# A change to a kernel

A Trainium2 kernel in Tile for eight cores. Each change is traced through the code before it is run; then its result is given, and at the end why.

## The inputs

From the reference program:

~~~python
kernel_name = 'mk_audio_tower_d1_tok_audfeat256_r4_b8ccdb'
~~~

The reference program's inputs, by name, type and shape, before any split over the cores:

~~~text
x: bfloat16 [128, 375, 64]
L0_tok_A_log: bfloat16 [3, 64, 64]
L0_tok_D: bfloat16 [3, 64]
L0_tok_W_dbc: bfloat16 [3, 129, 64]
L0_tok_W_dt: bfloat16 [3, 64, 1]
L0_tok_b_dt: bfloat16 [3, 64]
L0_attn_Wqkv: bfloat16 [192, 64]
L0_attn_bqkv: bfloat16 [192]
L0_attn_Wproj: bfloat16 [64, 64]
L0_attn_bproj: bfloat16 [64]
L0_attn_temperature: bfloat16 [1, 8, 1, 1]
L0_ffn_router_w1: bfloat16 [64, 32]
L0_ffn_router_b1: bfloat16 [32]
L0_ffn_router_w2: bfloat16 [32, 6]
L0_ffn_router_b2: bfloat16 [6]
L0_ffn_expert_w1: bfloat16 [6, 64, 64]
L0_ffn_expert_b1: bfloat16 [6, 64]
L0_ffn_expert_w2: bfloat16 [6, 64, 64]
L0_ffn_expert_b2: bfloat16 [6, 64]
L0_ffn_expert_w3: bfloat16 [6, 64, 64]
L0_ffn_expert_b3: bfloat16 [6, 64]
~~~

## The kernel

This version passes the check below. Parts that the changes do not touch are left out, as marked.

~~~python
import math
import concourse.bass as bass
import concourse.tile as tile
from concourse import mybir
BF = mybir.dt.bfloat16
F32 = mybir.dt.float32
AF = mybir.ActivationFunctionType
ALU = mybir.AluOpType
AX = mybir.AxisListType
NB = 16
E = 64
N = 64
TC = 32
STREAMS = ((0, 6), (6, 12), (12, 16))
NATS = ((0, 0, 128), (0, 128, 128), (0, 256, 118), (1, 0, 128), (1, 128, 58), (2, 0, 64), (2, 64, 29))
NEXT = {0: (3, 0), 1: (3, 64), 2: (4, 0), 3: (5, 0), 4: (6, 0)}
def input_shard_spec():
    return {"x": (("core_a", "core_b", "hbm"), None, None)}
def kernel(tc, ins, outs):
    nc = tc.nc
    out = outs[0]
    x = ins["x"]
    nc.scalar.preload_act_table_set("natural_log_exp_and_others")
    with tc.sbuf_pool(name="const", bufs=1) as cp, tc.tile_pool(
        name="dram", bufs=1, space=bass.MemoryType.DRAM
    ) as dp:
        ident = cp.tile([128, 128], BF, name="ident")
# ... lines 28 to 32 left out
        halfid = cp.tile([128, 128], BF, name="halfid")
        nc.gpsimd.tensor_scalar(halfid[:], ident[:], 0.5, None, op0=ALU.mult)
        sel2 = cp.tile([128, 2, 2, 128], BF, name="sel2")
        nc.gpsimd.memset(sel2[:], 0.0)
        pm = cp.tile([128, 64], BF, name="pm")
# ... lines 38 to 47 left out
        row0 = cp.tile([128, 128], BF, name="row0")
        nc.gpsimd.memset(row0[:], 0.0)
        nc.gpsimd.memset(row0[0:1, :], 1.0)
        ones_row = cp.tile([1, 128], BF, name="ones_row")
# ... lines 52 to 55 left out
        for i in range(2):
            xn_ = cp.tile([128, NB * E], F32, name=f"xn{i}")
# ... lines 58 to 66 left out
        ):
            spare = [0]
            def pt(k, shape=(128, 512), dt=F32):
                if k == 0 and "go" not in spare:
                    spare[0] += 1
                    return psh.tile(list(shape), dt, name=f"h{spare[0] % 3}")
                return psp.tile(list(shape), dt, name="pp")
            def wload(l):
                al = tp.tile([64, 64], BF, name="al")
                wn = tp.tile([128, 2, 64], BF, name="wn")
                rows = tp.tile([1, 4, 64], BF, name="rows")
                bd = cp.tile([128, 2, 64], BF, name=f"bdt{l}")
                nc.gpsimd.memset(bd[:], 0.0)
                for d in range(2):
                    nc.sync.dma_start(out=rows[:, d, :], in_=ins["L0_tok_W_dbc"][l, 0:1, :])
                nc.sync.dma_start(out=rows[:, 2, :], in_=ins["L0_tok_W_dt"][l].rearrange("e r -> r e"))
                for d in range(2):
                    nc.sync.dma_start(out=bd[0:1, d, :], in_=ins["L0_tok_b_dt"][l:l + 1, :])
                for d in range(2):
                    nc.sync.dma_start(out=wn[:, d, :], in_=ins["L0_tok_W_dbc"][l, 1:129, :])
                nc.sync.dma_start(out=al[:], in_=ins["L0_tok_A_log"][l])
                bdt.append(bd)
                db = cp.tile([128, 64], BF, name=f"dbc{l}")
                nc.sync.dma_start(out=db[:], in_=ins["L0_tok_D"][l, :].partition_broadcast(128))
                dbc.append(db)
                return al, wn, rows
            def weights(l, tiles):
                al, wn, rows = tiles
                wm = cp.tile([128, 3, 128], BF, name=f"wmov{l}")
                nc.gpsimd.memset(wm[:], 0.0)
                wc = cp.tile([128, 2, 2, 64], BF, name=f"wcd{l}")
                nc.gpsimd.memset(wc[:], 0.0)
                wl = cp.tile([128, 128], BF, name=f"wlo{l}")
                nc.gpsimd.memset(wl[:], 0.0)
                for _ in range(8):
                    yield
                zo = pt(l)
                nc.tensor.matmul(zo[:, 0:64], lhsT=rows[:, 0:2, :].rearrange("p a b -> p (a b)"),
                                 rhs=rows[:, 2, :], start=True, stop=True)
                for d in range(2):
                    h = slice(d * 64, (d + 1) * 64)
                    nc.scalar.copy(wm[h, 0, h], zo[h, 0:64])
                    nc.vector.tensor_tensor(wl[h, h], zo[h, 0:64], wm[h, 0, h], op=ALU.subtract)
                for _ in range(6):
                    yield
                aps = pt(l)
                for e2 in range(2):
                    nc.tensor.matmul(
                        aps[e2 * 64:(e2 + 1) * 64, 0:32],
                        lhsT=al[e2 * 32:(e2 + 1) * 32, :],
                        rhs=ident[e2 * 32:(e2 + 1) * 32, e2 * 32:(e2 + 1) * 32],
                        start=True, stop=True,
                    )
                a_ = cp.tile([128, 32], F32, name=f"asc{l}")
                nc.scalar.activation(a_[:], aps[:, 0:32], AF.Exp)
                nc.gpsimd.tensor_scalar(a_[:], a_[:], -1.0, None, op0=ALU.mult)
                asc.append(a_)
                for _ in range(6):
                    yield
                wt = pt(l, [128, 1024], BF)
                nc.tensor.transpose(wt[:, 0:128], wn[:].rearrange("p d e -> p (d e)"), ident[:])
                wts = tp.tile([128, 128], BF, name="wts")
                nc.scalar.copy(wts[:], wt[:, 0:128])
                for d in range(2):
                    h = slice(d * 64, (d + 1) * 64)
                    nc.gpsimd.tensor_copy(wm[h, 1, h], wts[h, 0:64])
                    nc.gpsimd.tensor_copy(wm[h, 2, h], wts[h, 64:128])
                    nc.gpsimd.tensor_copy(wc[h, d], wts[h, 64:128].unsqueeze(1).to_broadcast([64, 2, 64]))
                wmov.append(wm)
                wlo.append(wl)
                wcd.append(wc)
                yield
# ... lines 139 to 145 left out
            xT = bp.tile([128, 8, 128], BF, name="xT")
            ysb = bp.tile([128, 32, 64], BF, name="ysb")
# ... lines 148 to 150 left out
            def padded():
                for i in range(2):
                    w = bp.tile([128, TC, 128], BF, name=f"wb{i}")
                    nc.vector.memset(w[:], 0.0)
                    wb.append(w)
                for i in range(2):
                    m = bp.tile([128, TC // 4, 512], BF, name=f"mt{i}")
                    nc.vector.memset(m[:], 0.0)
                    mt.append(m)
                for i in range(2):
                    c = bp.tile([128, 128, 4, 4, 2], BF, name=f"cb{i}")
                    nc.gpsimd.memset(c[:], 0.0)
                    cb.append(c)
            def zero_fill():
                for i in range(3):
                    ud = dp.tile([2, TC, 16, 512], BF, name=f"useg{i}")
                    nc.sync.dma_start(
                        out=ud[:].rearrange("e t b c -> (e t b c)").rearrange("(r p f) -> p r f", p=128, f=TC * 64),
                        in_=ysb[:].rearrange("p a b -> p (a b)").unsqueeze(1).to_broadcast([128, 2, 2048]),
                    )
                    useg.append(ud)
            def load_x(k):
                l, t0, T = NATS[k]
                nc.sync.dma_start(out=rows16(k % 2)[:T], in_=x[:, t0:t0 + T, :].rearrange("b t e -> t b e"))
            def prep(k, gap=6):
                l, t0, T = NATS[k]
                r = state[k]
                if l == 0:
                    xn = xb = rows16(k % 2)
                else:
                    xn = rows32(k % 2)
                    xb_ = tp.tile([128, NB, E], BF, name="dl")
# ... lines 183 to 195 left out
                dl = tp.tile([128, NB, E], BF, name="dl")
                ds = dp.tile([2, T, 16, 32], BF, name=f"ds{k}")
                zf_ = tp.tile([128, 2, 512], F32, name="zs")
# ... lines 199 to 215 left out
                def neg_abs(hb):
                    sp[hb] = tp.tile([128, 512], F32, name=f"sp{hb}")
                    if k == 0 or k >= 4:
                        nc.vector.scalar_tensor_tensor(sp[hb][:], zs[hb], -1.0, zs[hb], op0=ALU.mult, op1=ALU.min)
                    else:
                        nc.gpsimd.tensor_scalar(sp[hb][:], zs[hb], 0.0, -2.0, op0=ALU.max, op1=ALU.mult)
                        nc.gpsimd.tensor_tensor(sp[hb][:], sp[hb][:], zs[hb], op=ALU.add)
                        nc.gpsimd.tensor_scalar(zs[hb], zs[hb], 0.0, None, op0=ALU.max)
                def log1p(hb):
                    nc.scalar.activation(sp[hb][:], sp[hb][:], AF.Exp)
                    nc.scalar.activation(sp[hb][:], sp[hb][:], AF.Ln, bias=1.0)
                def fin(hb):
                    dst = dl[:, hb * 8:hb * 8 + 8, :].rearrange("t b e -> t (b e)")
                    if k == 0 or k >= 4:
                        nc.vector.scalar_tensor_tensor(dst, zs[hb], 0.0, sp[hb][:], op0=ALU.max, op1=ALU.add)
                    else:
                        nc.gpsimd.tensor_tensor(dst, zs[hb], sp[hb][:], op=ALU.add)
                bt = tp.tile([128, NB, N], BF, name="bt")
                ct = tp.tile([128, NB, N], BF, name="ct")
                def bcproj(j, dst, hb):
                    z = pt(k, [128, 4, 128])
                    for i in range(4):
                        nc.tensor.matmul(z[:, i, :], lhsT=xT[:, hb * 4 + i, :], rhs=wmov[l][:, j, :],
                                         start=(i == 0), stop=(i == 3))
                        yield
                    nc.scalar.copy(
                        dst[:, hb * 8:hb * 8 + 8, :].rearrange("t b e -> t (b e)"),
                        z[:].rearrange("t a b -> t (a b)"),
                    )
                    for _ in range(gap):
                        yield
# ... lines 247 to 278 left out
                u = tp.tile([128, NB, E], BF, name="u", bufs=2)
# ... lines 280 to 288 left out
                bs = dp.tile([T, 16, 64], BF, name=f"bs{k}")
# ... lines 290 to 313 left out
                cbs = tp.tile([128, NB, 32], F32, name="sp0")
# ... lines 315 to 322 left out
                gf = tp.tile([128, NB, E], F32, name="zs")
# ... lines 324 to 326 left out
                g2 = tp.tile([128, 2, NB, E], BF, name="g2", bufs=2)
# ... lines 328 to 332 left out
            def load_a(j, lo=0, hi=TC, piece=8):
                k, s0, n = achunks[j]
                if j not in abufs:
                    ab = bp.tile([128, TC, 16, 32], BF, name="ab", bufs=3)
                    abufs[j] = ab
                ab = abufs[j]
                n = min(n, hi)
                ds = state[k]["ds"]
                for o in range(lo, n, piece):
                    m = min(piece, n - o)
                    for e2 in range(2):
                        nc.sync.dma_start(
                            out=ab[e2 * 64:(e2 + 1) * 64, o:o + m].rearrange("p t b g -> p (t b g)"),
                            in_=ds[e2, s0 + o:s0 + o + m].rearrange("t b g -> (t b g)").partition_broadcast(64),
                        )
            def decay(j, g, lo, hi):
                ab = abufs[j]
                l = NATS[achunks[j][0]][0]
                nc.scalar.activation(ab[:, lo:hi, :, g], ab[:, lo:hi, :, g], AF.Exp, scale=asc[l][:, g:g + 1])
            def load_u(j):
                k, s0, n = achunks[j]
                r = state[k]
                ud, m, w = useg[j % 3], mt[j % 2], wb[j % 2]
                for e2 in range(2):
                    dst = ud[e2, 0:n]
                    nc.sync.dma_start(
                        out=bass.AP(dst.tensor, dst.offset, [[8192, n], [544, 16], [1, 32]]),
                        in_=r["u"][s0:s0 + n, :, e2 * 32:(e2 + 1) * 32],
                    )
                bs = r["bs"]
                for e2 in range(2):
                    h = slice(e2 * 64, (e2 + 1) * 64)
                    for t4 in range(4):
                        row = e2 * 64 + t4 * 16
                        nb = (n - t4 + 3) // 4
                        src = bs[s0 + t4]
                        nc.sync.dma_start(
                            out=w[row:row + 16, t4:t4 + 4 * (nb - 1) + 1:4, h],
                            in_=bass.AP(src.tensor, src.offset, [[64, 16], [4096, nb], [1, 64]]),
                        )
                nf, rem = n // 4, n % 4
                for e2 in range(2):
                    src = ud[e2, 0]
                    nc.sync.dma_start(
                        out=m[e2 * 64:e2 * 64 + 64, 0:nf, :],
                        in_=bass.AP(src.tensor, src.offset, [[512, 64], [4 * 8192, nf], [1, 512]]),
                    )
                    if rem:
                        src = ud[e2, nf * 4]
                        nc.sync.dma_start(
                            out=m[e2 * 64:e2 * 64 + rem * 16, nf, :],
                            in_=bass.AP(src.tensor, src.offset, [[512, rem * 16], [1, 512]]),
                        )
                ubufs[j] = (m, w)
            side = []
            def advance(cnt):
                for _ in range(cnt):
                    while side:
                        try:
                            next(side[0])
                            break
                        except StopIteration:
                            side.pop(0)
            def drain(g=None):
                while side:
                    if g is not None and g():
                        return
                    advance(1)
            ypend = []
            yst = {"hold": 0}
            def emit_y():
                k, tt, p, q = ypend.pop(0)
                l, t0, T = NATS[k]
                r = state[k]
                pool2 = l < 2
                slot = tt // 2 if pool2 else tt
                T2 = T // 2 if pool2 else T
                opens = slot % 16 == 0 and q == 0 and (not pool2 or tt % 2 == 0)
                closes = q == 3 and (not pool2 or tt % 2 == 1) and (slot % 16 == 15 or slot == T2 - 1)
                if opens:
                    r["y"] = psy.tile([128, 16, 4, 8], F32, name="yp")
                nc.tensor.matmul(
                    r["y"][:, slot % 16, q, :],
                    lhsT=p[:, 4 * q:4 * q + 4, :].rearrange("p b g -> p (b g)"),
                    rhs=r["cb"][:, tt, q, :, :].rearrange("p a b -> p (a b)"),
                    start=opens, stop=closes, skip_group_check=True,
                )
                if closes:
                    sl = slot // 16 * 16
                    ns = slot - sl + 1
                    nc.scalar.copy(
                        ysb[:, :, sl:sl + ns].rearrange("p c s -> p s c"),
                        r["y"][:, 0:ns].rearrange("p s q c -> p s (q c)"),
                    )
                    yst["hold"] = 9
                    if slot == T2 - 1:
                        r["ydone"] = True
                return closes
            def pump_y():
                if yst["hold"] > 0:
                    yst["hold"] -= 1
                    return
                cnt = 2 if len(ypend) > 6 else 1
                for _ in range(cnt):
                    if ypend and emit_y():
                        return
            hcur = {}
            def step(j, i):
                k, s0, n = achunks[j]
                l, t0, T = NATS[k]
                tt = s0 + i
                ab = abufs[j]
                m, w = ubufs[j]
                first = t0 + tt == 0
                p = tp.tile([128, 16, 32], BF, name="p", bufs=6)
                if first:
                    nc.gpsimd.memset(p[:], 0.0)
                for si, (b0, b1) in enumerate(STREAMS):
                    W = (b1 - b0) * 32
                    hn = psh.tile([128, 512], F32, name=f"h{si}")
                    nc.tensor.matmul(
                        hn[:, 0:W], lhsT=w[:, i, :], rhs=m[:, i // 4, b0 * 32:b1 * 32],
                        start=True, stop=first,
                    )
                    if not first:
                        pf = p[:, b0:b1, :].rearrange("p b g -> p (b g)")
                        nc.vector.tensor_tensor(
                            pf, ab[:, i, b0:b1, :].rearrange("p b g -> p (b g)"),
                            hcur[si][:, 0:W], op=ALU.mult,
                        )
                        nc.tensor.matmul(hn[:, 0:W], lhsT=ident[:], rhs=pf, start=False, stop=True)
                    hcur[si] = hn
                    for q in ((0,), (1, 2), (3,))[si]:
                        ypend.append((k, tt, p, q))
                    pump_y()
                    advance(2 if k >= 4 else 1)
            def yout(k):
                l, t0, T = NATS[k]
                r = state[k]
                while "ydone" not in r:
                    yield
                for _ in range(6):
                    yield
                pool2 = l < 2
                T2 = T // 2 if pool2 else T
                if pool2:
                    nk, base = NEXT[k]
                    dst = rows32(nk % 2)[base:base + T2]
                else:
                    dst = rows32(1)[t0:t0 + T2]
                z = psp.tile([128, 16, 32], F32, name="pp")
                for b in range(16):
                    nc.tensor.matmul(
                        z[:, b, :], lhsT=ysb[:, 2 * b:2 * b + 2, :].rearrange("p e s -> p (e s)"),
                        rhs=(halfid if pool2 else ident)[:, b % 4 * 32:b % 4 * 32 + 32],
                        start=(b == 0), stop=False, skip_group_check=True,
                    )
                    if b % 2:
                        yield
                for e2 in range(2):
                    for lo in range(2):
                        nc.tensor.matmul(
                            z[:].rearrange("t b e -> t (b e)"), lhsT=sel2[:, 0 if pool2 else 1, e2, :],
                            rhs=r["g"][:, lo, :, e2 * 32:e2 * 32 + 32],
                            start=False, stop=(e2 == 1 and lo == 1), skip_group_check=True,
                        )
                        yield
                for e2 in range(2):
                    nc.scalar.copy(dst[:, :, e2 * 32:e2 * 32 + 32], z[e2 * 64:e2 * 64 + T2])
                for _ in range(6):
                    yield
                r["out"] = True
            def tw_gen():
                for r in tail_weights(nc, ins, cp, pt, ident, tw):
                    yield
# ... lines 508 to 511 left out
            with order:
                load_x(0)
                w0 = wload(0)
                load_x(1)
                zero_fill()
                w1 = wload(1)
                padded()
                side.append(prep(0, 0))
                drain(lambda: "xT" in state[0])
                for _ in weights(0, w0):
                    pass
                drain(lambda: "ds" in state[0])
                load_a(0, 0, 16)
                drain(lambda: "ready" in state[0])
                spare.append("go")
                load_u(0)
                load_a(0, 16, 32)
                for lo in (0, 16):
                    for g in range(32):
                        decay(0, g, lo, lo + 16)
                load_a(1)
                def later(cnt):
                    for _ in range(cnt):
                        yield
                side.append(later(48))
                side.append(prep(1))
                side.append(weights(1, w1))
                need = {2: 0, 3: 1, 4: 2, 5: 3, 6: 4}
                have_u = {0}
                since = {1: (-1, 0)}
                last = len(achunks) - 1
                for j, (k, s0, n) in enumerate(achunks):
                    if j == 5:
                        side.append(tw_gen())
                    if j == 2:
                        load_x(2)
                        w2 = wload(2)
                        side.append(weights(2, w2))
                    gexp = 0
                    for i in range(n):
                        for jj in (j + 1, j + 2):
                            if jj > last:
                                continue
                            r = state[achunks[jj][0]]
                            if jj == j + 1 and jj not in have_u and "ready" in r:
                                load_u(jj)
                                have_u.add(jj)
                            if jj not in abufs and "ds" in r:
                                load_a(jj)
                                since[jj] = (j, i)
                        if j + 1 in abufs:
                            if since[j + 1][0] < j or i >= since[j + 1][1] + 6:
                                todo = 32 - gexp
                                for g in range(gexp, gexp + -(-todo // (n - i))):
                                    decay(j + 1, g, 0, achunks[j + 1][2])
                                    gexp += 1
                        step(j, i)
                    if j < last:
                        r = state[achunks[j + 1][0]]
                        if j + 1 not in abufs:
                            drain(lambda: "ds" in r)
                            load_a(j + 1)
                        for g in range(gexp, 32):
                            decay(j + 1, g, 0, achunks[j + 1][2])
                        if j + 1 not in have_u:
                            drain(lambda: "ready" in r)
                            load_u(j + 1)
                            have_u.add(j + 1)
                    if j == lastof[k]:
                        side.append(yout(k))
                        for kk, kd in need.items():
                            if kd == k:
                                side.append(prep(kk, 6 if kk < 5 else 8))
                while ypend:
                    emit_y()
                drain()
        tail(tc, nc, ins, out, ident, row0, rows32(1), tw)
def tail_weights(nc, ins, wp, pt, ident, w):
    G = lambda k: ins["L0_ffn_" + k][:]
    def tile_(name, shape, dt=BF, zero=True):
        t = wp.tile(shape, dt, name=name)
        if zero:
            nc.gpsimd.memset(t[:], 0.0)
        w[name] = t
        return t
# ... lines 597 to 605 left out
    r6 = wp.tile([1, 6], BF, name="r6")
    tempb = wp.tile([128, 8], BF, name="tempb")
# ... lines 608 to 612 left out
        ("wr2", G("router_w2").rearrange("d (o h) -> d o h", o=1), 32, 6, 1),
    )
    big = [tile_(name, [128, n, 2, cols]) for name, src, rows, cols, n in specs]
    for _ in range(60):
        yield
    for t, (name, src, rows, cols, n) in zip(big, specs):
        for d in range(2):
            nc.sync.dma_start(out=t[d * rows:(d + 1) * rows, :, d, :], in_=src)
        for _ in range(8):
# ... lines 622 to 627 left out
        for _ in range(8):
# ... lines 629 to 643 left out
    for _ in range(24):
# ... lines 645 to 657 left out
    for _ in range(8):
# ... lines 659 to 661 left out
def tail(tc, nc, ins, out, ident, row0, hfin, w):
    T = 93
    scale = float(8.0) ** 0.25
    with tc.sbuf_pool(name="tt", bufs=1) as tp:
        mine = tp.tile([128, 16, 64], BF, name="mine")
        nc.gpsimd.memset(mine[:], 0.0)
        v1 = tp.tile([128, 16, 8, 9], BF, name="v1")
        nc.gpsimd.memset(v1[:], 1.0)
        kz = tp.tile([128, 2, 8, T], BF, name="kz")
        nc.gpsimd.memset(kz[:], 0.0)
        gT = tp.tile([128, 8, T], BF, name="gT")
        nc.gpsimd.memset(gT[:], 0.0)
        h2 = tp.tile([128, 16, 64], F32, name="h2")
        hm = tp.tile([128, 8], BF, name="hm")
# ... lines 676 to 682 left out
        hmf = tp.tile([128, 8, 93], BF, name="hmf")
        nc.gpsimd.tensor_copy(hmf[:], hm[:].unsqueeze(2).to_broadcast([128, 8, 93]))
        c8 = tp.tile([128, 128], BF, name="c8")
        nc.gpsimd.memset(c8[:], 8.0)
        identf = tp.tile([128, 128], F32, name="identf")
        nc.gpsimd.tensor_copy(identf[:], ident[:])
        wr1f = tp.tile([128, 64], F32, name="wr1f")
        nc.gpsimd.tensor_copy(wr1f[:], w["wr1"][:, 0].rearrange("p a b -> p (a b)"))
        wr2f = tp.tile([128, 12], F32, name="wr2f")
        nc.gpsimd.tensor_copy(wr2f[:], w["wr2"][:, 0].rearrange("p a b -> p (a b)"))
        sel = tp.tile([128, 6, 2, 64], BF, name="sel")
# ... lines 694 to 698 left out
        o = tp.tile([128, 16, 64], BF, name="o")
        def layernorm(src, nm, hb, dt=BF):
            st = tp.tile([128, 4, 8], F32, name=f"st{nm}", bufs=2)
            bc = lambda a: a.unsqueeze(2).to_broadcast([T, 8, 64])
            nc.vector.tensor_reduce(st[0:T, 0], src, axis=AX.X, op=ALU.add)
            nc.vector.tensor_scalar(st[0:T, 1], st[0:T, 0], -1.0 / 64, None, op0=ALU.mult)
            xc = tp.tile([128, 8, 64], F32, name=f"xc{nm}", bufs=2)
            eng = nc.vector if hb == 0 else nc.gpsimd
            eng.tensor_tensor(xc[0:T], src, bc(st[0:T, 1]), op=ALU.add)
            sq = tp.tile([128, 8, 64], F32, name=f"sq{nm}", bufs=2)
            nc.scalar.activation(sq[0:T], xc[0:T], AF.Square, scale=0.125)
            nc.vector.tensor_reduce(st[0:T, 2], sq[0:T], axis=AX.X, op=ALU.add)
            nc.scalar.activation(st[0:T, 2], st[0:T, 2], AF.Ln, bias=w["root8"][0:T, 1:2])
            nc.scalar.activation(st[0:T, 3], st[0:T, 2], AF.Exp, scale=-0.5)
            xn = tp.tile([128, 8, 64], dt, name=f"xn{nm}", bufs=2)
            nc.vector.tensor_tensor(xn[0:T], xc[0:T], bc(st[0:T, 3]), op=ALU.mult)
            return xn
        def transpose4(pool, src_fn, evict):
            ps = pool.tile([128, 4, 128], BF, name="a")
            for b in range(4):
                nc.tensor.transpose(ps[:, b, 0:T], src_fn(b), ident[0:T, 0:T])
            evict(ps)
        def pairs(t, b):
            return t[0:T, 2 * b:2 * b + 2, :].rearrange("t b e -> t (b e)")
        with tc.psum_pool(name="tps", bufs=2) as pp:
            for hb in range(2):
                bs = slice(hb * 8, hb * 8 + 8)
                xn = layernorm(hfin[0:T, bs], "a", hb)
                xnT = tp.tile([128, 4, T], BF, name="xnT", bufs=2)
                transpose4(pp, lambda b: pairs(xn, b), lambda ps: nc.scalar.copy(xnT[:], ps[:, :, 0:T]))
                qk = tp.tile([128, 2, 8, 8, 8], F32, name="qk", bufs=2)
                sq2 = tp.tile([128, 2, 8, 8, 8], F32, name="sq2", bufs=2)
                for b in range(4):
                    ps = pp.tile([128, 2, 192], F32, name="a")
# ... lines 733 to 737 left out
                    bb = slice(2 * b, 2 * b + 2)
                    nc.vector.tensor_copy(qk[0:T, :, bb].rearrange("t a b h d -> t b a (h d)"), qkp)
                    nc.scalar.activation(sq2[0:T, :, bb].rearrange("t a b h d -> t b a (h d)"), qkp, AF.Square)
                    nc.vector.tensor_copy(v1[0:T, hb * 8 + 2 * b:hb * 8 + 2 * b + 2, :, 1:9],
                                   ps[0:T, :, 128:192].rearrange("t b (h d) -> t b h d", h=8))
                ss = tp.tile([128, 2, 8, 8], F32, name="ss", bufs=2)
                qkn = tp.tile([128, 2, 8, 8, 8], BF, name="qkn", bufs=2)
                for a in (1, 0):
                    nc.vector.tensor_reduce(ss[0:T, a].rearrange("t b h -> t (b h)"),
                                            sq2[0:T, a].rearrange("t b h d -> t (b h) d"), axis=AX.X, op=ALU.add)
                    floor = 1e-24 if a == 1 else 1e-24 / (scale * scale)
                    nc.vector.tensor_scalar(ss[0:T, a], ss[0:T, a], floor, None, op0=ALU.max)
                    nc.scalar.activation(ss[0:T, a], ss[0:T, a], AF.Ln, scale=float(2 ** 30))
                    nc.scalar.activation(ss[0:T, a], ss[0:T, a], AF.Exp, scale=-0.5, bias=w["root8"][0:T, 2:3])
                    if a == 0:
                        nc.gpsimd.tensor_tensor(ss[0:T, a], ss[0:T, a],
                                                w["temp"][0:T].unsqueeze(1).to_broadcast([T, 8, 8]), op=ALU.mult)
                    eng = nc.vector if a == 1 else nc.gpsimd
                    eng.tensor_tensor(qkn[0:T, a], qk[0:T, a],
                                      ss[0:T, a].unsqueeze(3).to_broadcast([T, 8, 8, 8]), op=ALU.mult)
                qT = tp.tile([128, 4, T], BF, name="qT", bufs=2)
                def kput(ps):
                    for d in range(2):
                        h = slice(d * 64, d * 64 + 64)
                        nc.scalar.copy(kz[h, d, hb * 4:hb * 4 + 4, :], ps[h, :, 0:T])
                flat = lambda a: qkn[0:T, a].rearrange("t b h d -> t b (h d)")
                transpose4(pp, lambda b: flat(1)[:, 2 * b:2 * b + 2, :].rearrange("t b e -> t (b e)"), kput)
                transpose4(pp, lambda b: flat(0)[:, 2 * b:2 * b + 2, :].rearrange("t b e -> t (b e)"),
                           lambda ps: nc.scalar.copy(qT[:], ps[:, :, 0:T]))
                for b in range(4):
                    qm = tp.tile([128, 8, T], BF, name="qm", bufs=3)
                    nc.vector.tensor_tensor(qm[:], qT[:, b, :].unsqueeze(1).to_broadcast([128, 8, T]), hmf[:], op=ALU.mult)
                    for d in range(2):
                        bb = hb * 8 + 2 * b + d
                        sps = pp.tile([128, 2, 512], F32, name="s")
# ... lines 773 to 775 left out
                        wt = tp.tile([128, 2, 4, T], BF, name="w", bufs=4)
                        wv = wt[0:T].rearrange("m i h n -> m i (h n)")
                        nc.scalar.activation(wv, sps[0:T, :, 0:4 * T], AF.Square, bias=w["root8"][0:T, 0:1])
                        if bb % 4 == 0:
                            av = pp.tile([128, 4, 8, 9], F32, name="b")
# ... lines 781 to 783 left out
                        if bb % 4 == 3:
# ... lines 785 to 787 left out
                            rc = tp.tile([128, 4, 8], F32, name="rc", bufs=2)
                            nc.vector.reciprocal(rc[0:T], av[0:T, :, :, 0])
                            nc.vector.tensor_tensor(
                                o[0:T, bb - 3:bb + 1].rearrange("t b (h d) -> t b h d", h=8), av[0:T, :, :, 1:9],
                                rc[0:T].unsqueeze(3).to_broadcast([T, 4, 8, 8]), op=ALU.mult)
                oT = tp.tile([128, 4, T], BF, name="oT", bufs=2)
                transpose4(pp, lambda b: pairs(o, hb * 4 + b), lambda ps: nc.scalar.copy(oT[:], ps[:, :, 0:T]))
                ps = pp.tile([128, 4, 128], F32, name="a")
                for i in range(4):
                    nc.tensor.matmul(ps[0:T, i], lhsT=oT[:, i, :], rhs=w["wpj"][:].rearrange("p a b -> p (a b)"), start=(i == 0), stop=False)
                    nc.tensor.matmul(ps[0:T, i], lhsT=row0[:, 0:T], rhs=w["brow"][:, 384:512], start=False, stop=(i == 3))
                nc.vector.tensor_tensor(h2[0:T, bs].rearrange("t b e -> t (b e)"),
                                        ps[0:T].rearrange("t a b -> t (a b)"),
                                        hfin[0:T, bs].rearrange("t b e -> t (b e)"), op=ALU.add)
        with tc.psum_pool(name="fps", bufs=1) as pp:
            every = [tp.tile([128, 8, 512], BF, name=f"every{i}") for i in range(2)]
            for hb in range(2):
                bs = slice(hb * 8, hb * 8 + 8)
                xn = layernorm(h2[0:T, bs], "b", hb, F32)
                yT = tp.tile([128, 4, T], BF, name="yT", bufs=2)
                psT = pp.tile([128, 4, 128], F32, name="a", bufs=2)
                for b in range(4):
                    nc.tensor.transpose(psT[:, b, 0:T], pairs(xn, b), identf[0:T, 0:T])
                nc.scalar.copy(yT[:], psT[:, :, 0:T])
                yTf = tp.tile([128, 4, T], F32, name="yTf", bufs=2)
                nc.vector.tensor_copy(yTf[:], psT[:, :, 0:T])
                yf = yT[:].rearrange("p b t -> p (b t)")
                NC_ = 4 * T
                def wide(lhsT, rhs):
                    ps = pp.tile([128, 512], F32, name="s", bufs=4)
                    nc.tensor.matmul(ps[:, 0:NC_], lhsT=lhsT, rhs=rhs, start=True, stop=True)
                    return ps
                rh = tp.tile([128, NC_], F32, name="rh", bufs=2)
                nc.gpsimd.memset(rh[64:128], 0.0)
                rps = pp.tile([128, 512], F32, name="s", bufs=4)
                nc.tensor.matmul(rps[0:64, 0:NC_], lhsT=wr1f[:], rhs=yTf[:].rearrange("p b t -> p (b t)"), start=True, stop=True)
                nc.scalar.activation(rh[0:64], rps[0:64, 0:NC_], AF.Relu, bias=w["bcf"][0:64, 12:13])
                lps = pp.tile([128, 4, 12], F32, name="a", bufs=2)
                for b in range(4):
                    nc.tensor.matmul(lps[0:T, b], lhsT=rh[:, b * T:(b + 1) * T], rhs=wr2f[:],
                                     start=(b == 0), stop=False, skip_group_check=True)
                nc.tensor.matmul(lps[0:T].rearrange("t a b -> t (a b)"), lhsT=row0[:, 0:T], rhs=w["rb2"][:, 0:8].rearrange("p a b -> p (a b)"),
                                 start=False, stop=True, skip_group_check=True)
                sm3 = lambda nm: tp.tile([128, 8, 6], F32, name=nm, bufs=2)
                sm2 = lambda nm: tp.tile([128, 8], F32, name=nm, bufs=2)
                bc = lambda a: a[0:T].unsqueeze(2).to_broadcast([T, 8, 6])
                lgs = lps[0:T].rearrange("t a (b e) -> t (a b) e", b=2)
                V = nc.vector
# ... lines 836 to 858 left out
                w1g = sm2("w1g")
                V.tensor_scalar(w1g[0:T], ex[0:T], 1.0, None, op0=ALU.add)
                V.reciprocal(w1g[0:T], w1g[0:T])
                V.tensor_tensor(ex[0:T], ex[0:T], w1g[0:T], op=ALU.mult)
                V.tensor_tensor(k1[0:T], k1[0:T], bc(w1g), op=ALU.mult)
                V.tensor_tensor(k2[0:T], k2[0:T], bc(ex), op=ALU.mult)
                gt = tp.tile([128, 8, 6], BF, name="gt", bufs=2)
                V.tensor_tensor(gt[0:T], k1[0:T], k2[0:T], op=ALU.add)
                gps = pp.tile([128, 4, 128], BF, name="a", bufs=2)
                for b in range(4):
# ... lines 869 to 871 left out
                fo = pp.tile([128, 4, 128], F32, name="fo", bufs=2)
# ... lines 873 to 875 left out
                for e in range(6):
                    ps = wide(w["w1"][:, e].rearrange("p a b -> p (a b)"), yf)
                    h1 = tp.tile([128, NC_], BF, name="h1", bufs=4)
# ... lines 879 to 883 left out
                    hh = tp.tile([128, NC_], BF, name="hh", bufs=6)
                    nc.scalar.activation(hh[:], ps[:, 0:NC_], AF.Relu, bias=w["bcf"][:, 6 + e:7 + e])
                    ps = wide(sel[:, e].rearrange("p a b -> p (a b)"), gTf)
                    hg = tp.tile([128, NC_], BF, name="hg", bufs=3)
                    nc.vector.tensor_tensor(hg[:], ps[:, 0:NC_], hh[:], op=ALU.mult)
                    for b in range(4):
                        nc.tensor.matmul(fo[0:T, b], lhsT=hg[:, b * T:(b + 1) * T], rhs=w["w3"][:, e].rearrange("p a b -> p (a b)"),
                                         start=False, stop=(e == 5 and b == 3), skip_group_check=True)
                nc.vector.tensor_tensor(mine[0:T, bs].rearrange("t b e -> t (b e)"), fo[0:T].rearrange("t a b -> t (a b)"),
                                        h2[0:T, bs].rearrange("t b e -> t (b e)"), op=ALU.add)
                part = mine[:, bs].rearrange("t b e -> t (b e)")
                with tc.collective(replica_groups=[list(range(8))], shared_outs=[every[hb][:]], sems=1) as cc:
                    (recv,) = cc.sems
                    cc.remote_dma_broadcast_einops(every[hb][:], part, remote_sem=recv, repeat="R p f -> S p R f")
# ... lines 898 to 901 left out
                        out=out[r * 16 + hb * 8:r * 16 + hb * 8 + 8].rearrange("b t e -> t b e"),
                        in_=every[hb][0:T, r].rearrange("t (b e) -> t b e", b=8),
                    )
~~~

## The check

Each version is built for the chip and then run in the instruction-level simulator with its race detector on. The run must end, and the outputs must be finite and agree with the reference within bounds. A version can fail by a data race, a semaphore race, a deadlock, NaN or inf, wrong values, a read of memory that it has not written, or a refusal by the build. The simulator fills memory that was never written with NaN and refuses most reads of bytes that still belong to an earlier tile. Tile gives a tile its slot at its first write; tiles of one tag take their slots in the order in which the code first writes them, while other ready work may be reordered; a deadlock over slots is found when the kernel is built.

## Change 1, to the kernel above

~~~diff
--- before.py
+++ after.py
@@ -76,7 +76,7 @@
                 wn = tp.tile([128, 2, 64], BF, name="wn")
                 rows = tp.tile([1, 4, 64], BF, name="rows")
                 bd = cp.tile([128, 2, 64], BF, name=f"bdt{l}")
-                nc.gpsimd.memset(bd[:], 0.0)
+                (nc.vector if l == 0 else nc.gpsimd).memset(bd[:], 0.0)
                 for d in range(2):
                     nc.sync.dma_start(out=rows[:, d, :], in_=ins["L0_tok_W_dbc"][l, 0:1, :])
                 nc.sync.dma_start(out=rows[:, 2, :], in_=ins["L0_tok_W_dt"][l].rearrange("e r -> r e"))
@@ -161,8 +161,8 @@
                     c = bp.tile([128, 128, 4, 4, 2], BF, name=f"cb{i}")
                     nc.gpsimd.memset(c[:], 0.0)
                     cb.append(c)
-            def zero_fill():
-                for i in range(3):
+            def zero_fill(*which):
+                for i in which:
                     ud = dp.tile([2, TC, 16, 512], BF, name=f"useg{i}")
                     nc.sync.dma_start(
                         out=ud[:].rearrange("e t b c -> (e t b c)").rearrange("(r p f) -> p r f", p=128, f=TC * 64),
@@ -172,7 +172,7 @@
             def load_x(k):
                 l, t0, T = NATS[k]
                 nc.sync.dma_start(out=rows16(k % 2)[:T], in_=x[:, t0:t0 + T, :].rearrange("b t e -> t b e"))
-            def prep(k, gap=6):
+            def prep(k, gap=4):
                 l, t0, T = NATS[k]
                 r = state[k]
                 if l == 0:
@@ -385,19 +385,28 @@
                         )
                 ubufs[j] = (m, w)
             side = []
-            def advance(cnt):
-                for _ in range(cnt):
-                    while side:
-                        try:
-                            next(side[0])
-                            break
-                        except StopIteration:
-                            side.pop(0)
+            credit = [0.0]
+            def advance():
+                if not side:
+                    credit[0] = 0.0
+                    return
+                credit[0] += side[0][1]()
+                while credit[0] >= 1.0 and side:
+                    credit[0] -= 1.0
+                    try:
+                        next(side[0][0])
+                    except StopIteration:
+                        side.pop(0)
             def drain(g=None):
                 while side:
                     if g is not None and g():
                         return
-                    advance(1)
+                    try:
+                        next(side[0][0])
+                    except StopIteration:
+                        side.pop(0)
+            def add(gen, rate=0.5):
+                side.append((gen, rate if callable(rate) else (lambda: rate)))
             ypend = []
             yst = {"hold": 0}
             def emit_y():
@@ -465,7 +474,7 @@
                     for q in ((0,), (1, 2), (3,))[si]:
                         ypend.append((k, tt, p, q))
                     pump_y()
-                    advance(2 if k >= 4 else 1)
+                    advance()
             def yout(k):
                 l, t0, T = NATS[k]
                 r = state[k]
@@ -513,10 +522,9 @@
                 load_x(0)
                 w0 = wload(0)
                 load_x(1)
-                zero_fill()
-                w1 = wload(1)
+                zero_fill(0)
                 padded()
-                side.append(prep(0, 0))
+                add(prep(0, 0))
                 drain(lambda: "xT" in state[0])
                 for _ in weights(0, w0):
                     pass
@@ -526,28 +534,31 @@
                 spare.append("go")
                 load_u(0)
                 load_a(0, 16, 32)
+                zero_fill(1, 2)
                 for lo in (0, 16):
                     for g in range(32):
                         decay(0, g, lo, lo + 16)
                 load_a(1)
+                w1 = wload(1)
                 def later(cnt):
                     for _ in range(cnt):
                         yield
-                side.append(later(48))
-                side.append(prep(1))
-                side.append(weights(1, w1))
+                def weights2():
+                    w2 = wload(2)
+                    yield from later(16)
+                    yield from weights(2, w2)
+                add(later(44))
+                add(prep(1))
+                add(weights(1, w1), 1)
                 need = {2: 0, 3: 1, 4: 2, 5: 3, 6: 4}
                 have_u = {0}
                 since = {1: (-1, 0)}
                 last = len(achunks) - 1
+                ej, eg = 1, 0
                 for j, (k, s0, n) in enumerate(achunks):
-                    if j == 5:
-                        side.append(tw_gen())
                     if j == 2:
                         load_x(2)
-                        w2 = wload(2)
-                        side.append(weights(2, w2))
-                    gexp = 0
+                        add(weights2(), 1)
                     for i in range(n):
                         for jj in (j + 1, j + 2):
                             if jj > last:
@@ -559,29 +570,46 @@
                             if jj not in abufs and "ds" in r:
                                 load_a(jj)
                                 since[jj] = (j, i)
-                        if j + 1 in abufs:
-                            if since[j + 1][0] < j or i >= since[j + 1][1] + 6:
-                                todo = 32 - gexp
-                                for g in range(gexp, gexp + -(-todo // (n - i))):
-                                    decay(j + 1, g, 0, achunks[j + 1][2])
-                                    gexp += 1
+                        quota = 0
+                        if ej == j + 1 and ej <= last:
+                            quota = -(-(32 - eg) // (n - i))
+                        elif not side and i % 2 == 0:
+                            quota = 1
+                        if quota and not side and i % 6 == 0:
+                            quota += 1
+                        while quota and ej <= min(last, j + 2) and ej in abufs and (
+                                since[ej][0] < j or i >= since[ej][1] + (8 if ej == j + 1 else 20)):
+                            decay(ej, eg, 0, achunks[ej][2])
+                            eg += 1
+                            quota -= 1
+                            if eg == 32:
+                                ej, eg = ej + 1, 0
                         step(j, i)
                     if j < last:
                         r = state[achunks[j + 1][0]]
                         if j + 1 not in abufs:
                             drain(lambda: "ds" in r)
                             load_a(j + 1)
-                        for g in range(gexp, 32):
-                            decay(j + 1, g, 0, achunks[j + 1][2])
+                            since[j + 1] = (j, n)
+                        while ej <= j + 1:
+                            decay(ej, eg, 0, achunks[ej][2])
+                            eg += 1
+                            if eg == 32:
+                                ej, eg = ej + 1, 0
                         if j + 1 not in have_u:
                             drain(lambda: "ready" in r)
                             load_u(j + 1)
                             have_u.add(j + 1)
                     if j == lastof[k]:
-                        side.append(yout(k))
+                        add(yout(k), 2 if k >= 3 else 0.5)
                         for kk, kd in need.items():
                             if kd == k:
-                                side.append(prep(kk, 6 if kk < 5 else 8))
+                                if kk >= 5:
+                                    add(prep(kk, 12), lambda kk=kk: 1 if "ds" in state[kk] else 2)
+                                else:
+                                    add(prep(kk))
+                        if k == 2:
+                            add(tw_gen(), 1)
                 while ypend:
                     emit_y()
                 drain()
@@ -613,7 +641,7 @@
         ("wr2", G("router_w2").rearrange("d (o h) -> d o h", o=1), 32, 6, 1),
     )
     big = [tile_(name, [128, n, 2, cols]) for name, src, rows, cols, n in specs]
-    for _ in range(60):
+    for _ in range(24):
         yield
     for t, (name, src, rows, cols, n) in zip(big, specs):
         for d in range(2):
@@ -720,12 +748,22 @@
             evict(ps)
         def pairs(t, b):
             return t[0:T, 2 * b:2 * b + 2, :].rearrange("t b e -> t (b e)")
+        def both(gen):
+            live = [gen(0), gen(1)]
+            while live:
+                for g in list(live):
+                    try:
+                        next(g)
+                    except StopIteration:
+                        live.remove(g)
         with tc.psum_pool(name="tps", bufs=2) as pp:
-            for hb in range(2):
+            def attention(hb):
                 bs = slice(hb * 8, hb * 8 + 8)
                 xn = layernorm(hfin[0:T, bs], "a", hb)
+                yield
                 xnT = tp.tile([128, 4, T], BF, name="xnT", bufs=2)
                 transpose4(pp, lambda b: pairs(xn, b), lambda ps: nc.scalar.copy(xnT[:], ps[:, :, 0:T]))
+                yield
                 qk = tp.tile([128, 2, 8, 8, 8], F32, name="qk", bufs=2)
                 sq2 = tp.tile([128, 2, 8, 8, 8], F32, name="sq2", bufs=2)
                 for b in range(4):
@@ -740,6 +778,7 @@
                     nc.scalar.activation(sq2[0:T, :, bb].rearrange("t a b h d -> t b a (h d)"), qkp, AF.Square)
                     nc.vector.tensor_copy(v1[0:T, hb * 8 + 2 * b:hb * 8 + 2 * b + 2, :, 1:9],
                                    ps[0:T, :, 128:192].rearrange("t b (h d) -> t b h d", h=8))
+                yield
                 ss = tp.tile([128, 2, 8, 8], F32, name="ss", bufs=2)
                 qkn = tp.tile([128, 2, 8, 8, 8], BF, name="qkn", bufs=2)
                 for a in (1, 0):
@@ -755,6 +794,7 @@
                     eng = nc.vector if a == 1 else nc.gpsimd
                     eng.tensor_tensor(qkn[0:T, a], qk[0:T, a],
                                       ss[0:T, a].unsqueeze(3).to_broadcast([T, 8, 8, 8]), op=ALU.mult)
+                yield
                 qT = tp.tile([128, 4, T], BF, name="qT", bufs=2)
                 def kput(ps):
                     for d in range(2):
@@ -764,6 +804,7 @@
                 transpose4(pp, lambda b: flat(1)[:, 2 * b:2 * b + 2, :].rearrange("t b e -> t (b e)"), kput)
                 transpose4(pp, lambda b: flat(0)[:, 2 * b:2 * b + 2, :].rearrange("t b e -> t (b e)"),
                            lambda ps: nc.scalar.copy(qT[:], ps[:, :, 0:T]))
+                yield
                 for b in range(4):
                     qm = tp.tile([128, 8, T], BF, name="qm", bufs=3)
                     nc.vector.tensor_tensor(qm[:], qT[:, b, :].unsqueeze(1).to_broadcast([128, 8, T]), hmf[:], op=ALU.mult)
@@ -790,6 +831,7 @@
                             nc.vector.tensor_tensor(
                                 o[0:T, bb - 3:bb + 1].rearrange("t b (h d) -> t b h d", h=8), av[0:T, :, :, 1:9],
                                 rc[0:T].unsqueeze(3).to_broadcast([T, 4, 8, 8]), op=ALU.mult)
+                        yield
                 oT = tp.tile([128, 4, T], BF, name="oT", bufs=2)
                 transpose4(pp, lambda b: pairs(o, hb * 4 + b), lambda ps: nc.scalar.copy(oT[:], ps[:, :, 0:T]))
                 ps = pp.tile([128, 4, 128], F32, name="a")
@@ -799,11 +841,14 @@
                 nc.vector.tensor_tensor(h2[0:T, bs].rearrange("t b e -> t (b e)"),
                                         ps[0:T].rearrange("t a b -> t (a b)"),
                                         hfin[0:T, bs].rearrange("t b e -> t (b e)"), op=ALU.add)
+                yield
+            both(attention)
         with tc.psum_pool(name="fps", bufs=1) as pp:
             every = [tp.tile([128, 8, 512], BF, name=f"every{i}") for i in range(2)]
-            for hb in range(2):
+            def ffn(hb):
                 bs = slice(hb * 8, hb * 8 + 8)
                 xn = layernorm(h2[0:T, bs], "b", hb, F32)
+                yield
                 yT = tp.tile([128, 4, T], BF, name="yT", bufs=2)
                 psT = pp.tile([128, 4, 128], F32, name="a", bufs=2)
                 for b in range(4):
@@ -817,6 +862,7 @@
                     ps = pp.tile([128, 512], F32, name="s", bufs=4)
                     nc.tensor.matmul(ps[:, 0:NC_], lhsT=lhsT, rhs=rhs, start=True, stop=True)
                     return ps
+                yield
                 rh = tp.tile([128, NC_], F32, name="rh", bufs=2)
                 nc.gpsimd.memset(rh[64:128], 0.0)
                 rps = pp.tile([128, 512], F32, name="s", bufs=4)
@@ -828,6 +874,7 @@
                                      start=(b == 0), stop=False, skip_group_check=True)
                 nc.tensor.matmul(lps[0:T].rearrange("t a b -> t (a b)"), lhsT=row0[:, 0:T], rhs=w["rb2"][:, 0:8].rearrange("p a b -> p (a b)"),
                                  start=False, stop=True, skip_group_check=True)
+                yield
                 sm3 = lambda nm: tp.tile([128, 8, 6], F32, name=nm, bufs=2)
                 sm2 = lambda nm: tp.tile([128, 8], F32, name=nm, bufs=2)
                 bc = lambda a: a[0:T].unsqueeze(2).to_broadcast([T, 8, 6])
@@ -862,6 +909,7 @@
                 V.tensor_tensor(ex[0:T], ex[0:T], w1g[0:T], op=ALU.mult)
                 V.tensor_tensor(k1[0:T], k1[0:T], bc(w1g), op=ALU.mult)
                 V.tensor_tensor(k2[0:T], k2[0:T], bc(ex), op=ALU.mult)
+                yield
                 gt = tp.tile([128, 8, 6], BF, name="gt", bufs=2)
                 V.tensor_tensor(gt[0:T], k1[0:T], k2[0:T], op=ALU.add)
                 gps = pp.tile([128, 4, 128], BF, name="a", bufs=2)
@@ -889,6 +937,7 @@
                     for b in range(4):
                         nc.tensor.matmul(fo[0:T, b], lhsT=hg[:, b * T:(b + 1) * T], rhs=w["w3"][:, e].rearrange("p a b -> p (a b)"),
                                          start=False, stop=(e == 5 and b == 3), skip_group_check=True)
+                    yield
                 nc.vector.tensor_tensor(mine[0:T, bs].rearrange("t b e -> t (b e)"), fo[0:T].rearrange("t a b -> t (a b)"),
                                         h2[0:T, bs].rearrange("t b e -> t (b e)"), op=ALU.add)
                 part = mine[:, bs].rearrange("t b e -> t (b e)")
@@ -902,3 +951,5 @@
                         out=out[r * 16 + hb * 8:r * 16 + hb * 8 + 8].rearrange("b t e -> t b e"),
                         in_=every[hb][0:T, r].rearrange("t (b e) -> t b e", b=8),
                     )
+                yield
+            both(ffn)
~~~

### Trace

1. Hunks in order.
 - `bd` memset: VectorE for l=0, GpSimd otherwise.
 - `zero_fill(*which)`: DRAM tiles `useg0..2`, sourced from `ysb`.
 - `prep` default gap goes from 6 to 4.
 - `side` now holds (generator, rate) pairs; `advance()` works on credit; `drain` and `add` follow.
 - Setup order: `zero_fill(0)` early, `zero_fill(1, 2)` after `load_a(0, 16, 32)`, `wload(1)` after `load_a(1)`, `wload(2)` inside `weights2`.
 - Decay: counters `ej, eg` replace `gexp`, reaching up to chunk j+2 of tag `ab`.
 - Rates on `yout` and `prep`; `tw_gen` is added after k=2 instead of at j==5; its first pause is 24.
 - `tail`: the two halves become generators `attention` and `ffn`, interleaved by `both`. PSUM tags are a, s, b, then a, s, fo.

2. `memset(bd)` on VectorE writes an SBUF bf16 tile at partition 0, which is legal. The DMA into `bd[0:1, d, :]` follows in the code, and Tile orders the overwrite. Closed.

3. Is `useg` filled before use? `load_u(0)` takes `useg[0 % 3]`, appended by `zero_fill(0)`. `zero_fill(1, 2)` is traced before the j loop, so `load_u(1)` and `load_u(2)` find their entries. The source `ysb` is overwritten only by `emit_y`, called from `step`, which comes later. Its zeroing is in lines left out, but the first fill stays at its old place. The list order is still 0, 1, 2.

4. List indices in `wload` and `weights`: `bdt` and `dbc` are appended in the order 0, 1, 2. `wload(1)` runs before `weights(1, w1)` is added. `weights2` is added at j==2, behind `weights(1)`, so `wload(2)` is traced after the reads of w1's `al`, `wn`, `rows`. Even with one slot for those tags, the earlier tile has its last reader before the next first write. `prep(3)` (l=1) is added at the end of j=7 and `prep(5)` (l=2) after j=15, both behind their weights. `asc[l]` for a decay is reached only once `"ds"` of that k exists, hence after those weights. Consistent.

5. Decay: is each (chunk, g) exponentiated exactly once, after loading and before `step`? Chunk 0 has its explicit loop. From `ej, eg = 1, 0` each call moves `eg`, and 32 moves `ej`. At j=0, i=0: `since[1]` is (-1, 0), so -1 < 0 holds; the quota is 32/32 = 1, raised only if `side` is empty. At i=31 the quota is whatever remains. At the end of j, `while ej <= j + 1` finishes the next chunk after `load_a(j + 1)`. Every load inside the loop sets `since`, and the end-of-chunk load sets `since[j + 1] = (j, n)`, so there is no KeyError. At j=20, `ej` is 21 and `min(last, j + 2)` stops the loop. Tag `ab` has 3 buffers for j, j+1, j+2; the tile for j+2 takes the slot of j-1, whose steps are traced already. Sound.

6. Can `drain` spin on `yout`, which yields until `"ydone"`? `drain` does not call `emit_y`. At the end of j=11, `drain` for k=3 may pass `yout(1)`, added after j=7. Its y rows were emitted during chunk 8, since `pump_y` runs three times a step and takes two when more than 6 wait. The same holds at j=15 with `yout(2)`, j=17 with `yout(3)` and j=19 with `yout(4)`. No spin.

7. Slower rates and `ysb`: `emit_y` of k+1 rewrites `ysb` at its first close, while `yout(k)` reads it in 16 matmuls. If `yout(k)` were traced too late, values would be wrong. For k=1 the first close is at tt=31, about 96 `advance` calls into chunk 4. `yout(0)` needs about 15 resumptions, so about 30 calls at 0.5. Ahead of it over chunks 0 to 3 (384 calls) stand `later(44)` at 90 calls, `prep(1)` at two calls per yield, `weights(1)` at about 22 and `weights2` at about 39. That leaves room for about 149 yields in `prep(0)`'s rest plus `prep(1)`; the printed part is four `bcproj` of 8, so 32, and the rest (zproj, transposes) is left out. `drain` up to "ready" pushes further where `prep` lags. The printed lines give no overrun.

8. The other tight place is `yout(3)` behind `tw_gen`, needing its reads before the close near the end of chunk 16. `tw_gen` runs at rate 1 and `yout(3)` at 2. With pauses 24 + 8 per spec + 2 × 8 + 24 + 8, `tw_gen` is over 100 resumptions, with spare calls in chunks 12 to 15 and 96 in chunk 16. `yout(4)` faces the close at tt=15 of chunk 18 (48 calls); `drain` has brought `prep(5)` to ready, and rate 2 needs about 8 calls for the reads. It fits unless unseen parts are long.

9. `load_x(2)` at j==2 overwrites `rows16(0)`. The remainder of `prep(0)` has 64 × 3 × 0.5 = 96 resumptions by then, and its gap is 0. `cb` and `g2` of k are reused by `prep(k + 2)`, queued behind `yout(k)`, which waits for `ydone`. Ordered.

10. Attention interleaving: banks are a 1, s 2, b 1, times 2 = 8, as before. `a` and `s` tiles are used up between yields in the printed lines. `av` stays open over four bb per half: two live, 2 buffers. Half 0's next `av` comes after both closes (bb=3, then bb=11). `qm` lives over two bb: two live, 3 buffers. `xnT`, `qk`, `qkn`, `qT`, `oT` have 2 buffers, one per half. `o`, `v1`, `kz`, `h2` are sliced by `hb`. Lambdas bind within each generator, so `xn` and `hb` do not mix. The `wt` consumer is left out.

11. FFN: banks a 2 + s 4 + fo 2 = 8. `lps` is held across a yield: two live, 2 buffers. `gps` of half 0 comes after half 0's `lps` reads, and `fo` has one buffer per half. `k1`, `k2`, `ex` cross a yield with 2 buffers each. Each e uses its `s` tiles before yielding. Both collectives remain in order 0, 1, each with its `with` closed before the yield.

12. Forecast: no printed line breaks. The riskiest new access is the `ysb` read in the slower `yout`, closed by FIFO `side`, the `drain` calls and the rate `2 if k >= 3 else 0.5`, with some doubt over unseen yield counts. A pass is expected; wrong values would be the next candidate.

Verdict before the run: it passes the check (chance of passing: 77 in 100).

### Result

The version passed the check.

## Why change 1 passed

A near version deadlocked:

~~~text
concourse.bass_interp.DeadlockException: Deadlock detected!
Tile rows_1695 (needed by I-1698, InstDMACopy from kernel.py::81) is waiting for a slot of tag 'rows' (without tag= or offset=, a tile's tag is its name) of pool 'tmp' (bufs=1); all of that tag's slots are held by rows_422.
If the tiles on a line above must be live at the same time, raise bufs= for their tag or give some of them another tag.
Core 0, ins I-1699, InstDMACopy from kernel.py::81 deadlocked waiting for instruction I-1698, InstDMACopy from kernel.py::81 to start in instruction I-1699
[cut]
~~~

From that version to this one:

~~~diff
--- before.py
+++ after.py
@@ -544,4 +544,8 @@
                     for _ in range(cnt):
                         yield
+                def weights2():
+                    w2 = wload(2)
+                    yield from later(16)
+                    yield from weights(2, w2)
                 add(later(44))
                 add(prep(1))
@@ -555,6 +559,5 @@
                     if j == 2:
                         load_x(2)
-                        w2 = wload(2)
-                        add(weights(2, w2), 1)
+                        add(weights2(), 1)
                     for i in range(n):
                         for jj in (j + 1, j + 2):
~~~

The change slows `side`: `add(weights(1, w1), 1)` stands behind `later(44)` and `prep(1)` at rate 0.5. So at j==2 `weights(1, w1)` may not yet have traced its last reads of `rows`, `wn` and `al`. The message gives tag `rows` of pool `tmp` as `bufs=1`, so a second `rows` tile gets the slot only after every reader of the first has run. A reader traced later is not fatal by itself: the kernel above traces `wload(1)` ahead of `weights(0, w0)` and passes. It is fatal if that reader in turn depends on work behind the waiting DMA.

The near version called `w2 = wload(2)` directly at j==2. Its message shows the outcome: `rows_1695`, needed by a DMA, waits for a slot held by `rows_422`. By elimination `rows_422` is w1's tile, since `weights(0, w0)` is run to its end before the loop; w1's reader, the `zo` matmul in `weights(1, w1)`, comes later in code order. The DMA waits for a release that later code must bring, and the next DMA, I-1699, waits for it; the rest of the chain is cut from the message.

Here `weights2` holds the `wload(2)` call in its own body. A generator's body does not run at `add(weights2(), 1)`; it starts when it reaches the head of `side`, and `side.pop(0)` puts that after `weights(1, w1)` has ended. The rule, same-tag tiles written in code order and sharing `bufs` slots, is the check's; the count of one slot is the message's. In the kernel before the change, `advance(1)` per stream step resumed `side` twice as often as rate 0.5 does, and the same direct call passed; how far `weights(1, w1)` had come by then depends on yields in left-out lines.

On a chip. No chip run of this version is shown, and a pass in the simulator leaves that open.

The trace in hindsight. The forecast was right. Step 4 decided it: it traced `wload(2)` behind `weights(1)` "Even with one slot for those tags", the case the message reports. It did not dwell on this; step 12 instead named the `ysb` read as the riskiest access, which the near version's run does not bear on.

Step 7's "about 149 yields" holds: the 384 + 96 calls up to the close, less 30 for `yout(0)` and 90 + 22 + 39 = 151 for the items ahead of it, leave 299, at two calls per yield. In step 7, "four `bcproj` of 8, so 32" holds for `prep(1)` with gap 4 only, not for `prep(0)` with gap 0. Step 11 is loose in saying that `ex` crosses a yield: its last printed read, in the product for `k2`, comes before that yield, and only `k1` and `k2` are read after it in the printed lines. Its conclusion does not change.

Steps 7 to 9 rested on yield counts in left-out lines of `prep` and `tail_weights`; the pass settles those doubts for the simulator.

To carry over. When a change slows or requeues deferred generators, check that each new first write of a one-slot tag is still traced after the earlier tile's last reader; starting the load inside the queued generator ensures that here.
